# A change to a kernel

A Trainium2 kernel in raw Bass. Each change is traced through the code before it is run; then its result is given, and at the end why.

## The inputs

From the reference program:

~~~python
kernel_name = 'mk_rec_standalone_d1_rec_r8_9dac78'
~~~

The reference program's inputs, by name, type and shape:

~~~text
r_cont_feats: float32 [2048, 13]
r_cat_feats: int32 [2048, 26]
L0_rec_bias: float32 [1]
L0_rec_cat_t1: float32 [26, 12500]
L0_rec_cat_t2: float32 [26, 12500, 64]
L0_rec_cont_t1: float32 [13]
L0_rec_cont_t2: float32 [13, 64]
L0_rec_W1: float32 [2496, 1024]
L0_rec_b1: float32 [1024]
L0_rec_g1: float32 [1024]
L0_rec_be1: float32 [1024]
L0_rec_W2: float32 [1024, 512]
L0_rec_b2: float32 [512]
L0_rec_g2: float32 [512]
L0_rec_be2: float32 [512]
L0_rec_W3: float32 [512, 1]
L0_rec_b3: float32 [1]
~~~

## The kernel

This version passes the check below.

~~~python
from contextlib import ExitStack
import concourse.bass as bass
from concourse import mybir
BATCH, CAT, CONT, VOCAB, DIM = 2048, 26, 13, 12500, 64
H1, H2 = 1024, 512
P = 128
EPS = 1e-5
TILES = BATCH // P
BT = 2
BLOCKS = TILES // BT
BC = BT * P
KT = CAT // 2
ROW = DIM + 1
PAIR = 2 * ROW
C1 = H1 // P
C2 = H2 // P
ACC_BANKS = C1 * BC // 512
TP = 3
CONT_KT = -(-CONT // 2)
NB2 = 512
LEAD = 2
ONE_AHEAD, CAUGHT_UP = 3, 7
AHEAD = 3
AHEAD_FIRST = 5
ADDED_BY_PE = 3
N2 = BATCH // NB2
EMPTY = 1
NORM_PARTS = [(0, 1), (1, 2), (2, 4), (4, 6), (6, 8)]
FM_STEPS = 7
ADDED_EARLY = 8
PAR = 2 * C1 + 4 * C2 + 2
CROWS = CONT + 1
def build(nc, table, cat, cont_t, cont_tab, cont_diag, w1, w2, b1_row, params, out):
    f32, f32r = mybir.dt.float32, mybir.dt.float32r
    i32, bf16 = mybir.dt.int32, mybir.dt.bfloat16
    ACT, ALU, AX = mybir.ActivationFunctionType, mybir.AluOpType, mybir.AxisListType
    ds = bass.ds
    base = -(-nc.sbuf_base // 32) * 32
    cursor = [base]
    def place(name, shape, dtype, size=4):
        n = size
        for d in shape[1:]:
            n *= d
        t = nc.alloc_sbuf_tensor_at(name, shape, dtype, offset=cursor[0])
        cursor[0] += -(-n // 32) * 32
        assert cursor[0] <= nc.sbuf_usable_end, (name, cursor[0])
        return t
    w1_at = cursor[0]
    w1_sb = place("w1_sb", [P, KT, H1], f32)
    h1 = place("h1", [P, C1, BATCH], f32)
    emb = place("emb", [P, BT, KT * PAIR], f32)
    x_sb = place("x_sb", [P, KT, BC], f32)
    w2raw = place("w2raw", [P, C1, H2], f32)
    w2hi = place("w2hi", [P, C1, H2], f32r)
    w2lo = place("w2lo", [P, C1, H2], f32r)
    m_sb = place("m_sb", [CROWS, H1], f32)
    cont_sb = place("cont_sb", [CROWS, BC], f32)
    cont_sq = place("cont_sq", [CONT, BC], f32)
    ctab = place("ctab", [CONT, ROW], f32)
    ctab_sq = place("ctab_sq", [CONT, DIM], f32)
    cnorm = place("cnorm", [CONT, 1], f32)
    diag = place("diag", [P, CONT_KT * CONT], f32)
    idx_all = place("idx_all", [P, (TILES + BT) * CAT], i32)
    idx_off = place("idx_off", [P, CAT], i32)
    idx_now = place("idx_now", [P, BT, CAT], i32)
    ident = place("ident", [P, P], f32)
    par = place("par", [P, PAR], f32)
    junk = place("junk", [P, P], bf16, 2)
    misc_sb = place("misc_sb", [P, BT, ROW + 1], f32)
    last_tot = place("last_tot", [P, BT, PAIR], f32)
    last_add = place("last_add", [P, BT, PAIR], f32)
    ssum = place("ssum", [P, BT, DIM], f32)
    ssum_sq = place("ssum_sq", [P, BT, DIM], f32)
    lin0 = place("lin0", [P, BT], f32)
    lin1 = place("lin1", [P, BT], f32)
    lin = place("lin", [P, TILES], f32)
    ssq = place("ssq", [P, TILES], f32)
    esq = place("esq", [P, TILES, KT], f32)
    eps = place("eps", [P, 1], f32)
    warm = place("warm", [P, 1], f32)
    stats1 = place("stats1", [P, C1, BLOCKS, 6], f32)
    mv1 = place("mv1", [P, C1, 2], f32)
    bn1 = place("bn1", [P, 5, C1], f32)
    kt_bytes = H1 * 4
    hhi = nc.alloc_sbuf_tensor_at("hhi", [P, C1, NB2], f32r, offset=w1_at)
    hlo = nc.alloc_sbuf_tensor_at("hlo", [P, C1, NB2], f32r, offset=w1_at + 4 * kt_bytes)
    hfull = nc.alloc_sbuf_tensor_at("hfull", [P, 2, NB2], f32, offset=w1_at + 8 * kt_bytes)
    cursor[0] = w1_at + 9 * kt_bytes
    esq_sum = place("esq_sum", [P, TILES], f32)
    fm_a = place("fm_a", [P, TILES], f32)
    fm_b = place("fm_b", [P, TILES], f32)
    fm = place("fm", [P, TILES], f32)
    stats2 = place("stats2", [P, C2, N2, 6], f32)
    mv2 = place("mv2", [P, C2, 2], f32)
    bn2 = place("bn2", [P, 6, C2], f32)
    prob = place("prob", [TILES, P, 2], f32)
    ones = place("ones", [P, 2 * TILES], f32)
    w3_last = place("w3_last", [P, 2 * TILES], f32)
    out_shift = place("out_shift", [P, 1], f32)
    raw = h1[:, :, :].rearrange("p c (s n) -> p (c s) n", n=H1)
    STD, RSTD, SCALE, MEAN_SCALE, SHIFT, MEAN = range(6)
    g1, be1 = (par[:, i * C1:(i + 1) * C1] for i in range(2))
    b2, g2, be2, w3 = (par[:, 2 * C1 + i * C2:2 * C1 + (i + 1) * C2] for i in range(4))
    bias_col, b3_col = par[:, PAR - 2:PAR - 1], par[:, PAR - 1:PAR]
    with ExitStack() as ctx:
        bank = [ctx.enter_context(nc.psum_tensor(f"bank{i}", [P, 512], f32)) for i in range(8)]
        acc = [bank[q // 2][:, q % 2 * BC:q % 2 * BC + BC] for q in (0, *range(2, C1), 1)]
        tp = [bank[ACC_BANKS + i][:, 0:BC] for i in range(TP)]
        z = bank[4][0:TILES, 0:P]
        misc = bank[ACC_BANKS][:, BC:BC + BT * 128].rearrange("p (j c) -> p j c", j=BT)
        tot = bank[ACC_BANKS + TP][:, 0:BT * PAIR].rearrange("p (j c) -> p j c", j=BT)
        def sem(name):
            return ctx.enter_context(nc.semaphore(name))
        idx_first, idx_in, par_in, diag_in, ctab_in = sem("idx_first"), sem("idx_in"), sem("par_in"), sem("diag_in"), sem("ctab_in")
        b1_in, cont_ones = sem("b1_in"), sem("cont_ones")
        wc_in = [sem(f"wc_in{j}") for j in range(CONT_KT)]
        w1_in = [sem(f"w1_in{k}") for k in range(KT)]
        cont_in = sem("cont_in")
        off_made, ident_zero, ident_made = sem("off_made"), sem("ident_zero"), sem("ident_made")
        idx_step = sem("idx_step")
        idx_ready = sem("idx_ready")
        gathered = [sem(f"gathered{k}") for k in range(KT)]
        slot_open = sem("slot_open")
        m_done, m_ready = sem("m_done"), sem("m_ready")
        cnorm_ready, cont_sq_ready, cont_used = sem("cnorm_ready"), sem("cont_sq_ready"), sem("cont_used")
        transposed, x_ready = sem("transposed"), sem("x_ready")
        acc_full, last_full = sem("acc_full"), sem("last_full")
        acc_free = [sem(f"acc_free{m}") for m in range(ACC_BANKS)]
        squared, summed = sem("squared"), sem("summed")
        misc_full, misc_read = sem("misc_full"), sem("misc_read")
        fm_step = sem("fm_step")
        stats1_done, mean1_ready = sem("stats1_done"), sem("mean1_ready")
        std1_ready, norm1_ready = sem("std1_ready"), sem("norm1_ready")
        norm_step = sem("norm_step")
        eps_ready = sem("eps_ready")
        w2_in, w2hi_ready, w2_ready = sem("w2_in"), sem("w2hi_ready"), sem("w2_ready")
        h_high, h_full, h_split = sem("h_high"), sem("h_full"), sem("h_split")
        h_used = [sem(f"h_used{k}") for k in range(C1 - 1)]
        acc2_full, acc2_free = sem("acc2_full"), sem("acc2_free")
        stats2_done, mean2_ready = sem("stats2_done"), sem("mean2_ready")
        std2_ready, norm2_ready = sem("std2_ready"), sem("norm2_ready")
        fin_step = sem("fin_step")
        out2_ready, u_ready = sem("out2_ready"), sem("u_ready")
        ones_ready, shift_ready = sem("ones_ready"), sem("shift_ready")
        strip_zero = sem("strip_zero")
        fm_ready, z_done, prob_ready, neg_ready = (
            sem("fm_ready"), sem("z_done"), sem("prob_ready"), sem("neg_ready"))
        out_done = sem("out_done")
        def x_done(b, k):
            return b * KT + (k + 1 + TP)
        def tp_free(b, k):
            if k >= TP:
                return x_done(b, k - TP)
            return b * KT + (k if k else TP)
        def bank2(n, m):
            return bank[(n + 1) % 2 * C2 + m][:, :]
        HELD = [(0, C1 - 1)] + [(2 * m - 1, 2 * m) for m in range(1, ACC_BANKS)]
        LAST_AT = [0, 1, 1, 2, 2, 3, 3, 4]
        W2_AT = {k: k - LEAD for k in range(LEAD, C1 + LEAD)}
        NEXT_AT = {1: 0, 3: 1}
        CLOSE = {1: (1, 2), 2: (2, 2), 3: (1, 2), 4: (1, 2), 5: (1, 2)}
        CLOSE.update({k: (3, 1) for k in (0, *range(6, KT))})
        block = ctx.enter_context(nc.Block())
        @block.sync
        def _(sp):
            first = BT * CAT
            sp.dma_start(idx_all[:, 0:first], cat[:, 0:first]).then_inc(idx_first, 16)
            sp.dma_start(idx_all[:, first:TILES * CAT], cat[:, first:]).then_inc(idx_in, 16)
            rows = w1[CAT * DIM:, :]
            for j in range(CONT_KT):
                held = min(P, CONT * DIM - j * P)
                sp.dma_start(raw[0:held, j, :], rows[j * P:j * P + held, :]).then_inc(wc_in[j], 16)
            sp.wait_ge(cont_ones, 1)
            sp.dma_start(cont_sb[0:CONT, :], cont_t[:, 0:BC]).then_inc(cont_in, 16)
            for k in range(KT):
                sp.dma_start(w1_sb[:, k, :], w1[k * P:(k + 1) * P, :]).then_inc(w1_in[k], 16)
            with sp.Fori(1, BLOCKS) as b:
                sp.wait_ge(cont_used, b + EMPTY)
                sp.dma_start(cont_sb[0:CONT, :], cont_t[:, ds(b * BC, BC)]).then_inc(cont_in, 16)
            for k in range(C1):
                sp.dma_start(w2raw[:, k, :], w2[k * P:(k + 1) * P, :]).then_inc(w2_in, 16)
            sp.wait_ge(neg_ready, 1)
            sp.wait_ge(prob_ready, 1)
            sp.dma_start(out, prob[:, :, :].rearrange("p t c -> p (t c)")).then_inc(out_done, 16)
            sp.wait_ge(out_done, 16)
        @block.gpsimd
        def _(pool):
            nc.gpsimd.iota(idx_off[:, :], pattern=[[VOCAB, CAT]], base=0,
                           channel_multiplier=0).then_inc(off_made, 1)
            nc.gpsimd.memset(ident[:, :], 1.0).then_inc(ident_zero, 1)
            pool.wait_ge(ident_zero, 1)
            nc.gpsimd.affine_select(out=ident[:, :], in_=ident[:, :], compare_op=ALU.is_equal, fill=0.0,
                                    base=0, pattern=[[-1, P]], channel_multiplier=1).then_inc(ident_made, 1)
            def slot_rows(k, g):
                j, half = divmod(g, 2)
                at = k * PAIR + half * ROW
                f = 2 * k + half
                nc.gpsimd.indirect_dma_start(
                    out=emb[:, j, at:at + ROW], out_offset=None, in_=table,
                    in_offset=bass.IndirectOffsetOnAxis(ap=idx_now[:, j, f:f + 1], axis=0),
                ).then_inc(gathered[k], 16)
            def wait_transposed(b, k):
                pool.wait_ge(transposed, b * KT + (KT + k + 1))
            def gather(b, ahead, close):
                for k in range(KT):
                    wait_transposed(b, k - ahead)
                    pool.wait_ge(idx_ready, b * KT + (k + 1))
                    pool.sem_inc(slot_open, 1)
                    for g in range(2 * BT):
                        if k in close and close[k][0] == g:
                            wait_transposed(b, k - close[k][1])
                            pool.sem_inc(slot_open, 1)
                        slot_rows(k, g)
            gather(0, AHEAD_FIRST, {})
            with pool.Fori(1, BLOCKS - 1) as b:
                gather(b, AHEAD, CLOSE)
            gather(BLOCKS - 1, AHEAD, {})
        @block.scalar
        def _(act):
            act.dma_start(diag[:, :], cont_diag).then_inc(diag_in, 16)
            act.dma_start(ctab[:, :], cont_tab).then_inc(ctab_in, 16)
            act.dma_start(par[:, :], params).then_inc(par_in, 16)
            act.dma_start(m_sb[CONT:CROWS, :], b1_row).then_inc(b1_in, 16)
            for free in acc_free:
                act.sem_inc(free, EMPTY)
            act.sem_inc(squared, BT * KT)
            act.sem_inc(x_ready, TP)
            act.wait_ge(ctab_in, 16)
            nc.scalar.activation(ctab_sq[:, :], ctab[:, 0:DIM], ACT.Square,
                                 accum_out=cnorm[:, :]).then_inc(cnorm_ready, 1)
            act.wait_ge(m_done, 1)
            for half in range(2):
                nc.scalar.activation(m_sb[0:CONT, half * 512:(half + 1) * 512], bank[half][0:CONT, :],
                                     ACT.Copy).then_inc(m_ready, 1)
            act.wait_ge(par_in, 16)
            def x_copy(b, k):
                act.wait_ge(transposed, (b + 1) * KT + (k + 1))
                nc.scalar.activation(x_sb[:, k, :], tp[k % TP], ACT.Copy).then_inc(x_ready, 1)
            def square(b, k):
                act.wait_ge(gathered[k], 16 * 2 * BT * (b + 1))
                for j in range(BT):
                    act.wait_ge(squared, (b + 1) * (BT * KT) + (BT * k + j))
                    nc.scalar.activation(junk[:, :], emb[:, j, k * PAIR + 1:k * PAIR + 1 + P], ACT.Square,
                                         accum_out=esq[:, ds(b * BT + j, 1), k]).then_inc(squared, 1)
            def copy_sums(b, m):
                first, second = HELD[m]
                nc.scalar.activation(h1[:, first:second + 1:second - first, ds(b * BC, BC)],
                                     bank[m][:, :].rearrange("p (c n) -> p c n", n=BC),
                                     ACT.Copy).then_inc(acc_free[m], 1)
            def sums_out(b, m):
                act.wait_ge(acc_full, b * ACC_BANKS + (m + 1 + EMPTY))
                copy_sums(b, m)
            def last_sums_out(m):
                act.wait_ge(stats1_done, C1 * (BLOCKS - 1) + HELD[m][1] + 1)
                copy_sums(BLOCKS - 1, m)
            def cont_squares(b):
                act.wait_ge(cont_in, 16 * (b + 1))
                nc.scalar.activation(cont_sq[:, :], cont_sb[0:CONT, :], ACT.Square).then_inc(cont_sq_ready, 1)
            cont_squares(0)
            for k in range(LEAD):
                square(0, k)
                x_copy(0, k)
            with act.Fori(0, BLOCKS - 1) as b:
                for k in range(LEAD, KT):
                    square(b, k)
                    x_copy(b, k)
                    if k == KT // 2:
                        cont_squares(b + 1)
                for m in range(ACC_BANKS):
                    sums_out(b, m)
                    if m in NEXT_AT:
                        square(b + 1, NEXT_AT[m])
                        x_copy(b + 1, NEXT_AT[m])
            b = BLOCKS - 1
            for k in range(LEAD, KT):
                x_copy(b, k)
                if k < ADDED_EARLY:
                    square(b, k)
                if k in W2_AT:
                    i = W2_AT[k]
                    act.wait_ge(w2_in, 16 * C1)
                    nc.scalar.activation(w2hi[:, i, :], w2raw[:, i, :], ACT.Copy).then_inc(w2hi_ready, 1)
            act.wait_ge(eps_ready, 1)
            nc.scalar.activation(warm[:, :], eps[:, :], ACT.Sqrt)
            def std(bn, mv, lo, hi, mean_ready, std_ready):
                act.wait_ge(mean_ready, hi)
                nc.scalar.activation(bn[:, STD, lo:hi], mv[:, lo:hi, 1], ACT.Sqrt,
                                     bias=eps[:, :]).then_inc(std_ready, 1)
            def std1(part_no):
                std(bn1, mv1, *NORM_PARTS[part_no], mean1_ready, std1_ready)
            def hidden_high(n, k):
                src = h1[:, k, n * NB2:(n + 1) * NB2]
                if n >= 1:
                    if k < C1 - 1:
                        act.wait_ge(h_used[k], n)
                    else:
                        act.wait_ge(acc2_full, n * C2)
                nc.scalar.activation(hhi[:, k, :], src, ACT.Relu, bias=bn1[:, SHIFT, k:k + 1],
                                     scale=bn1[:, SCALE, k:k + 1]).then_inc(h_high, 1)
            def hidden_full(n, k):
                i = n * C1 + k
                if i >= 2:
                    act.wait_ge(h_split, i - 1)
                nc.scalar.activation(hfull[:, i % 2, :], h1[:, k, n * NB2:(n + 1) * NB2], ACT.Relu,
                                     bias=bn1[:, SHIFT, k:k + 1],
                                     scale=bn1[:, SCALE, k:k + 1]).then_inc(h_full, 1)
            def sums2_out(n, m):
                act.wait_ge(stats2_done, n * C2 + m + 1)
                nc.scalar.activation(h1[:, m, n * NB2:(n + 1) * NB2], bank2(n, m), ACT.Identity,
                                     bias=b2[:, m:m + 1]).then_inc(acc2_free, 1)
            std1(0)
            act.wait_ge(norm1_ready, 1)
            hidden_high(0, 0)
            std1(1)
            hidden_full(0, 0)
            act.wait_ge(norm1_ready, 2)
            hidden_high(0, 1)
            hidden_full(0, 1)
            std1(2)
            last_sums_out(1)
            act.wait_ge(norm1_ready, 3)
            hidden_high(0, 2)
            hidden_full(0, 2)
            last_sums_out(2)
            std1(3)
            hidden_high(0, 3)
            hidden_full(0, 3)
            act.wait_ge(norm1_ready, 4)
            hidden_high(0, 4)
            hidden_full(0, 4)
            std1(4)
            last_sums_out(3)
            hidden_high(0, 5)
            hidden_full(0, 5)
            last_sums_out(0)
            act.wait_ge(norm1_ready, 5)
            for k in range(6, C1):
                hidden_high(0, k)
                hidden_full(0, k)
            for k in range(ADDED_EARLY, KT):
                square(b, k)
            for n in range(1, N2):
                for k in range(C1):
                    hidden_high(n, k)
                    hidden_full(n, k)
                for m in range(C2):
                    sums2_out(n - 1, m)
            def out2(m, n):
                act.wait_ge(acc2_free, (N2 - 1) * C2 + (m + 1 if n == N2 - 1 else 0))
                x = h1[:, m, n * NB2:(n + 1) * NB2]
                nc.scalar.activation(x, x, ACT.Relu, bias=bn2[:, SHIFT, m:m + 1],
                                     scale=bn2[:, SCALE, m:m + 1]).then_inc(out2_ready, 1)
            for m in range(C2 - 1):
                std(bn2, mv2, m, m + 1, mean2_ready, std2_ready)
                sums2_out(N2 - 1, m)
                act.wait_ge(norm2_ready, m + 1)
                for n in range(N2):
                    out2(m, n)
            m = C2 - 1
            std(bn2, mv2, m, m + 1, mean2_ready, std2_ready)
            act.wait_ge(norm2_ready, m + 1)
            for n in range(N2 - 1):
                out2(m, n)
            act.wait_ge(shift_ready, 1)
            nc.scalar.activation(h1[:, m, (N2 - 1) * NB2:], bank2(N2 - 1, m), ACT.Relu, bias=out_shift[:, :],
                                 scale=bn2[:, SCALE, m:m + 1]).then_inc(out2_ready, 1)
            nc.scalar.activation(warm[:, :], eps[:, :], ACT.Sigmoid)
            act.wait_ge(z_done, 1)
            nc.scalar.activation(prob[:, :, 1], z, ACT.Sigmoid).then_inc(prob_ready, 1)
        @block.vector
        def _(dve):
            for free in (misc_read, fm_step):
                dve.sem_inc(free, EMPTY)
            dve.sem_inc(summed, KT)
            nc.vector.memset(eps[:, :], EPS).then_inc(eps_ready, 1)
            nc.vector.memset(idx_all[:, TILES * CAT:], 0)
            nc.vector.memset(cont_sb[:, :], 1.0).then_inc(cont_ones, 1)
            count = [0]
            def counted(ins):
                count[0] += 1
                ins.then_inc(idx_step, 1)
                dve.wait_ge(idx_step, count[0])
            SCRATCH_KT = 4
            def find_rows(t0, t1, to):
                cols = slice(t0 * CAT, t1 * CAT)
                x = idx_all[:, cols]
                w = emb[:, 1, SCRATCH_KT * PAIR:][:, cols]
                counted(nc.vector.tensor_scalar(w, x, 0, VOCAB, ALU.is_lt, ALU.mult))
                counted(nc.vector.tensor_tensor(w, w, x, ALU.add))
                counted(nc.vector.tensor_scalar(w, w, 0, VOCAB - 1, ALU.max, ALU.min))
                dve.wait_ge(off_made, 1)
                counted(nc.vector.tensor_tensor(to,
                                                w.rearrange("p (t f) -> p t f", f=CAT),
                                                idx_off[:, :].unsqueeze(1).to_broadcast([P, t1 - t0, CAT]),
                                                ALU.add))
            def stage_indices(k, first_tile):
                src = idx_all[:, :].rearrange("p (t f) -> p t f", f=CAT)
                nc.vector.tensor_copy(idx_now[:, :, 2 * k:2 * k + 2],
                                      src[:, ds(first_tile, BT), 2 * k:2 * k + 2]).then_inc(idx_ready, 1)
            dve.wait_ge(idx_first, 16)
            find_rows(0, BT, idx_now[:, :, :])
            dve.sem_inc(idx_ready, SCRATCH_KT)
            dve.wait_ge(idx_in, 16)
            find_rows(BT, TILES, idx_all[:, BT * CAT:TILES * CAT].rearrange("p (t f) -> p t f", f=CAT))
            dve.sem_inc(idx_ready, KT - SCRATCH_KT)
            def add_up(b, k):
                rows = emb[:, :, k * PAIR:(k + 1) * PAIR]
                dve.wait_ge(gathered[k], 16 * 2 * BT * (b + 1))
                if k == 0:
                    nc.vector.tensor_copy(tot, rows).then_inc(summed, 1)
                else:
                    dve.wait_ge(summed, (b + 1) * KT + k)
                    nc.vector.tensor_tensor(tot, rows, tot, ALU.add).then_inc(summed, 1)
            def keep_misc(b):
                dve.wait_ge(misc_full, b + 1)
                dve.wait_ge(x_ready, x_done(b, 0))
                nc.vector.tensor_copy(misc_sb[:, :, :], misc[:, :, 0:ROW + 1]).then_inc(misc_read, 1)
            def fm_terms(b, tot):
                def done_steps(n):
                    dve.wait_ge(fm_step, FM_STEPS * b + (n + EMPTY))
                dve.wait_ge(misc_read, b + (1 + EMPTY))
                nc.vector.tensor_tensor(ssum[:, :, :], tot[:, :, 1:1 + DIM], misc_sb[:, :, 0:DIM],
                                        ALU.add).then_inc(fm_step, 1)
                nc.vector.tensor_tensor(lin0[:, :], tot[:, :, 0], misc_sb[:, :, DIM],
                                        ALU.add).then_inc(fm_step, 1)
                done_steps(2)
                nc.vector.tensor_tensor(ssum[:, :, :], tot[:, :, 1 + DIM:1 + P], ssum[:, :, :],
                                        ALU.add).then_inc(fm_step, 1)
                nc.vector.tensor_tensor(lin1[:, :], tot[:, :, PAIR - 1], lin0[:, :], ALU.add).then_inc(fm_step, 1)
                done_steps(4)
                nc.vector.tensor_tensor(ssum_sq[:, :, :], ssum[:, :, :], ssum[:, :, :],
                                        ALU.mult).then_inc(fm_step, 1)
                nc.vector.scalar_tensor_tensor(out=lin[:, ds(b * BT, BT)], in0=misc_sb[:, :, DIM + 1],
                                               scalar=-0.5, in1=lin1[:, :], op0=ALU.mult,
                                               op1=ALU.add).then_inc(fm_step, 1)
                done_steps(6)
                nc.vector.tensor_reduce(ssq[:, ds(b * BT, BT)], ssum_sq[:, :, :], AX.X,
                                        ALU.add).then_inc(fm_step, 1)
            def stats(b, m):
                dve.wait_ge(acc_free[m], b + (1 + EMPTY))
                for c in HELD[m]:
                    nc.vector.bn_stats(stats1[:, c, ds(b, 1), :].rearrange("p b s -> p (b s)"),
                                       h1[:, c, ds(b * BC, BC)]).then_inc(stats1_done, 1)
            def start_block(b, k):
                add_up(b, k)
                stage_indices(k, (b + 1) * BT)
                if k == 0:
                    keep_misc(b)
            for k in range(LEAD):
                start_block(0, k)
            with dve.Fori(0, BLOCKS - 1) as b:
                for k in range(LEAD, KT):
                    add_up(b, k)
                    stage_indices(k, (b + 1) * BT)
                dve.wait_ge(summed, (b + 2) * KT)
                fm_terms(b, tot)
                for m in range(ACC_BANKS):
                    stats(b, m)
                    if m in NEXT_AT:
                        start_block(b + 1, NEXT_AT[m])
            b = BLOCKS - 1
            for k in range(LEAD, KT):
                if k < ADDED_EARLY:
                    add_up(b, k)
                if k == ADDED_EARLY - 1:
                    dve.wait_ge(summed, (b + 1) * KT + ADDED_EARLY)
                    nc.vector.tensor_copy(last_tot[:, :, :], tot).then_inc(summed, 1)
                if k in W2_AT:
                    i = W2_AT[k]
                    dve.wait_ge(w2hi_ready, i + 1)
                    nc.vector.tensor_tensor(w2lo[:, i, :], w2raw[:, i, :], w2hi[:, i, :].bitcast(f32),
                                            ALU.subtract).then_inc(w2_ready, 1)
            steps = [0]
            def chained(ins):
                steps[0] += 1
                ins.then_inc(norm_step, 1)
                dve.wait_ge(norm_step, steps[0])
            def norm(bn, mv, bias, g, be, lo, hi, std_ready, part_no, norm_ready):
                mean, one = mv[:, lo:hi, 0], hi - lo == 1
                if bias is not None:
                    chained(nc.vector.tensor_tensor(bn[:, MEAN, lo:hi], mean, bias[:, lo:hi], ALU.add))
                    mean = bn[:, MEAN, lo:hi]
                dve.wait_ge(std_ready, part_no + 1)
                chained(nc.vector.reciprocal(bn[:, RSTD, lo:hi], bn[:, STD, lo:hi]))
                scaled = nc.vector.tensor_tensor(bn[:, SCALE, lo:hi], g[:, lo:hi], bn[:, RSTD, lo:hi], ALU.mult)
                if one:
                    steps[0] += 1
                    scaled.then_inc(norm_step, 1)
                    chained(nc.vector.scalar_tensor_tensor(
                        out=bn[:, MEAN_SCALE, lo:hi], in0=bn[:, RSTD, lo:hi], scalar=g[:, lo:hi],
                        in1=mean, op0=ALU.mult, op1=ALU.mult))
                else:
                    chained(scaled)
                    chained(nc.vector.tensor_tensor(bn[:, MEAN_SCALE, lo:hi], mean,
                                                    bn[:, SCALE, lo:hi], ALU.mult))
                nc.vector.tensor_tensor(bn[:, SHIFT, lo:hi], be[:, lo:hi], bn[:, MEAN_SCALE, lo:hi],
                                        ALU.subtract).then_inc(norm_ready, 1)
            def last_stats(c):
                dve.wait_ge(last_full, LAST_AT[c] + 1)
                nc.vector.bn_stats(stats1[:, c, b, :], acc[c]).then_inc(stats1_done, 1)
            def mean1(c):
                dve.wait_ge(stats1_done, C1 * b + c + 1)
                nc.vector.bn_aggr(mv1[:, c, :],
                                  stats1[:, c, :, :].rearrange("p b s -> p (b s)")).then_inc(mean1_ready, 1)
            def norm1(part_no):
                lo, hi = NORM_PARTS[part_no]
                dve.wait_ge(mean1_ready, hi)
                norm(bn1, mv1, None, g1, be1, lo, hi, std1_ready, part_no, norm1_ready)
            def h_low(n, k):
                i = n * C1 + k
                dve.wait_ge(h_full, i + 1)
                nc.vector.tensor_tensor(hlo[:, k, :], hfull[:, i % 2, :], hhi[:, k, :].bitcast(f32),
                                        ALU.subtract).then_inc(h_split, 1)
            def statistics2(n, m):
                dve.wait_ge(acc2_full, n * C2 + m + 1)
                nc.vector.bn_stats(stats2[:, m, n, :], bank2(n, m)).then_inc(stats2_done, 1)
            last_stats(0)
            mean1(0)
            norm1(0)
            last_stats(1)
            mean1(1)
            last_stats(2)
            norm1(1)
            last_stats(3)
            mean1(2)
            mean1(3)
            h_low(0, 0)
            h_low(0, 1)
            norm1(2)
            last_stats(4)
            last_stats(5)
            mean1(4)
            mean1(5)
            h_low(0, 2)
            last_stats(6)
            last_stats(7)
            mean1(6)
            mean1(7)
            norm1(3)
            h_low(0, 3)
            norm1(4)
            for k in range(4, C1):
                h_low(0, k)
            for i, strip in enumerate((ones, w3_last)):
                nc.vector.memset(strip[:, :], 0.0).then_inc(strip_zero, 1)
                dve.wait_ge(strip_zero, i + 1)
            nc.vector.memset(ones[:, TILES:TILES + 1], 1.0).then_inc(ones_ready, 1)
            nc.vector.tensor_copy(w3_last[:, TILES:TILES + 1], w3[:, C2 - 1:]).then_inc(ones_ready, 1)
            rows = emb[:, :, :].rearrange("p j (k c) -> p j c k", c=PAIR)[:, :, :, ADDED_EARLY:KT]
            chained(nc.vector.tensor_reduce(last_add[:, :, :], rows, AX.X, ALU.add))
            chained(nc.vector.tensor_tensor(last_tot[:, :, :], last_tot[:, :, :], last_add[:, :, :], ALU.add))
            fm_terms(b, last_tot)
            dve.wait_ge(fm_step, FM_STEPS * BLOCKS + EMPTY)
            dve.wait_ge(squared, (BLOCKS + 1) * BT * KT)
            chained(nc.vector.tensor_reduce(esq_sum[:, :], esq[:, :, :], AX.X, ALU.add))
            chained(nc.vector.tensor_tensor(fm_a[:, :], ssq[:, :], esq_sum[:, :], ALU.subtract))
            chained(nc.vector.scalar_tensor_tensor(out=fm_b[:, :], in0=fm_a[:, :], scalar=0.5, in1=lin[:, :],
                                                   op0=ALU.mult, op1=ALU.add))
            nc.vector.tensor_scalar(fm[:, :], fm_b[:, :], bias_col, b3_col, ALU.add, ALU.add).then_inc(fm_ready, 1)
            for n in range(1, N2):
                for k in range(C1):
                    h_low(n, k)
                for m in range(C2):
                    statistics2(n - 1, m)
            def weighted(m, n):
                dve.wait_ge(out2_ready, m * N2 + n + 1)
                cols = slice(n * NB2, (n + 1) * NB2)
                u, x, w = h1[:, 0, cols], h1[:, m, cols], w3[:, m:m + 1]
                if m == 0:
                    nc.vector.tensor_scalar(u, x, w, None, ALU.mult).then_inc(u_ready, 1)
                else:
                    dve.wait_ge(u_ready, (m - 1) * N2 + n + 1)
                    nc.vector.scalar_tensor_tensor(out=u, in0=x, scalar=w, in1=u, op0=ALU.mult,
                                                   op1=ALU.add).then_inc(u_ready, 1)
            def mean2(m):
                dve.wait_ge(stats2_done, (N2 - 1) * C2 + m + 1)
                nc.vector.bn_aggr(mv2[:, m, :],
                                  stats2[:, m, :, :].rearrange("p n s -> p (n s)")).then_inc(mean2_ready, 1)
                dve.wait_ge(mean2_ready, m + 1)
            for m in range(C2):
                statistics2(N2 - 1, m)
                mean2(m)
                norm(bn2, mv2, b2, g2, be2, m, m + 1, std2_ready, m, norm2_ready)
                if m < C2 - 1:
                    for n in range(N2 - (m == C2 - 2)):
                        weighted(m, n)
            dve.wait_ge(norm2_ready, C2)
            scale, shift = bn2[:, SCALE, m:m + 1], bn2[:, SHIFT, m:m + 1]
            nc.vector.scalar_tensor_tensor(out=out_shift[:, :], in0=scale, scalar=b2[:, m:m + 1], in1=shift,
                                           op0=ALU.mult, op1=ALU.add).then_inc(shift_ready, 1)
            weighted(m - 1, N2 - 1)
            for n in range(ADDED_BY_PE, N2):
                weighted(m, n)
            dve.wait_ge(prob_ready, 1)
            nc.vector.tensor_scalar(prob[:, :, 0], prob[:, :, 1], -1.0, 1.0, ALU.mult, ALU.add).then_inc(neg_ready, 1)
        @block.tensor
        def _(pe):
            for free in (cont_used, acc_full):
                pe.sem_inc(free, EMPTY)
            pe.sem_inc(transposed, KT)
            pe.wait_ge(diag_in, 16)
            for j in range(CONT_KT):
                pe.wait_ge(wc_in[j], 16)
                rows = P if 2 * j + 1 < CONT else DIM
                for half in range(2):
                    done = nc.tensor.matmul(bank[half][0:CONT, :], diag[0:rows, j * CONT:(j + 1) * CONT],
                                            raw[0:rows, j, half * 512:(half + 1) * 512],
                                            start=(j == 0), stop=(j == CONT_KT - 1))
            done.then_inc(m_done, 1)
            pe.wait_ge(ident_made, 1)
            pe.wait_ge(ctab_in, 16)
            pe.wait_ge(cnorm_ready, 1)
            pe.wait_ge(m_ready, 2)
            pe.wait_ge(b1_in, 16)
            def transpose(b, k):
                s = k % TP
                if k == TP:
                    pe.wait_ge(misc_read, b + (1 + EMPTY))
                pe.wait_ge(gathered[k], 16 * 2 * BT * (b + 1))
                pe.wait_ge(x_ready, tp_free(b, k))
                for j in range(BT):
                    done = nc.tensor.transpose(tp[s][:, j * P:(j + 1) * P],
                                               emb[:, j, k * PAIR + 1:k * PAIR + 1 + P], ident[:, :])
                done.then_inc(transposed, 1)
            def x_wait(b, k):
                pe.wait_ge(x_ready, x_done(b, k))
                pe.wait_ge(w1_in[k], 16)
            def product(k, c, stop=False):
                return nc.tensor.matmul(acc[c], w1_sb[:, k, c * P:(c + 1) * P], x_sb[:, k, :], start=False,
                                        stop=stop, skip_group_check=True)
            def multiply(b, k):
                x_wait(b, k)
                for c in range(C1):
                    if k == KT - 1 and c == C1 - 1:
                        pe.wait_ge(stats1_done, C1 * (BLOCKS - 1) + 1)
                    done = product(k, c, k == KT - 1)
                    if k == KT - 1 and c in (0, 2, 4, 6, 7):
                        done.then_inc(last_full, 1)
            def finish(b):
                for k in range(KT - LEAD, KT):
                    x_wait(b, k)
                for m in range(ACC_BANKS):
                    for k in range(KT - LEAD, KT):
                        for c in HELD[m]:
                            done = product(k, c, k == KT - 1)
                    done.then_inc(acc_full, 1)
                    if m in NEXT_AT:
                        if NEXT_AT[m] == 0:
                            misc_products(b + 1)
                        transpose(b + 1, NEXT_AT[m])
            def misc_products(b):
                pe.wait_ge(cont_in, 16 * (b + 1))
                pe.wait_ge(x_ready, tp_free(b, 0))
                pe.wait_ge(cont_sq_ready, b + 1)
                for j in range(BT):
                    cols = slice(j * P, (j + 1) * P)
                    nc.tensor.matmul(misc[:, j, 0:ROW], cont_sb[0:CONT, cols], ctab[:, :], start=True, stop=True)
                    done = nc.tensor.matmul(misc[:, j, ROW:ROW + 1], cont_sq[:, cols], cnorm[:, :],
                                            start=True, stop=True)
                done.then_inc(misc_full, 1)
            def continuous(b):
                for m in range(ACC_BANKS):
                    pe.wait_ge(acc_free[m], b + EMPTY)
                    for c in HELD[m]:
                        done = nc.tensor.matmul(acc[c], m_sb[:, c * P:(c + 1) * P], cont_sb[:, :],
                                                start=(c == HELD[m][0]), stop=False, skip_group_check=True)
                done.then_inc(cont_used, 1)
            misc_products(0)
            for k in range(LEAD):
                transpose(0, k)
            with pe.Fori(0, BLOCKS - 1) as b:
                continuous(b)
                for k in range(LEAD, KT):
                    transpose(b, k)
                    multiply(b, k - LEAD)
                finish(b)
            b = BLOCKS - 1
            continuous(b)
            done = 0
            for k in range(LEAD, KT):
                transpose(b, k)
                behind = LEAD if k < ONE_AHEAD else 1 if k < CAUGHT_UP else 0
                for i in range(done, k + 1 - behind):
                    multiply(b, i)
                done = k + 1 - behind
            terms = ((w2hi, hhi), (w2lo, hhi), (w2hi, hlo))
            def products(n, k, m, which):
                cols = slice(m * P, (m + 1) * P)
                for i in which:
                    w, x = terms[i]
                    done = nc.tensor.matmul(bank2(n, m), w[:, k, cols], x[:, k, :],
                                            start=(k == 0 and i == 0), stop=(k == C1 - 1 and i == 2))
                if k == C1 - 1 and i == 2:
                    done.then_inc(acc2_full, 1)
                return done
            pe.wait_ge(summed, BLOCKS * KT + ADDED_EARLY + 1)
            for n in range(N2 - 1):
                if n == 1:
                    for m in range(ACC_BANKS):
                        pe.wait_ge(acc_free[m], BLOCKS + EMPTY)
                if n >= 2:
                    pe.wait_ge(acc2_free, (n - 1) * C2)
                for k in range(C1):
                    pe.wait_ge(h_high, n * C1 + k + 1)
                    pe.wait_ge(w2_ready, k + 1)
                    for m in range(C2):
                        products(n, k, m, (0, 1))
                    pe.wait_ge(h_split, n * C1 + k + 1)
                    for m in range(C2):
                        done = products(n, k, m, (2,))
                    if k < C1 - 1:
                        done.then_inc(h_used[k], 1)
            n = N2 - 1
            pe.wait_ge(acc2_free, (n - 1) * C2)
            for m in range(C2):
                for k in range(C1):
                    if m == 0:
                        pe.wait_ge(h_split, n * C1 + k + 1)
                    products(n, k, m, (0, 1, 2))
            def z_parts(m, n, strip, stop=False):
                for t in range(n * NB2 // P, (n + 1) * NB2 // P):
                    done = nc.tensor.matmul(z, strip[:, TILES - t:2 * TILES - t], h1[:, m, t * P:(t + 1) * P],
                                            start=False, stop=stop, skip_group_check=True)
                return done
            pe.wait_ge(acc2_free, (N2 - 1) * C2)
            pe.wait_ge(ones_ready, 2)
            pe.wait_ge(fm_ready, 1)
            nc.tensor.matmul(z, fm[:, :], ident[:, :], start=True, stop=False, skip_group_check=True)
            for n in range(ADDED_BY_PE):
                pe.wait_ge(u_ready, (C2 - 2) * N2 + n + 1)
                z_parts(0, n, ones)
            m = C2 - 1
            for n in range(ADDED_BY_PE):
                pe.wait_ge(out2_ready, m * N2 + n + 1)
                z_parts(m, n, w3_last, True)
            for n in range(ADDED_BY_PE, N2):
                pe.wait_ge(u_ready, m * N2 + n + 1 - ADDED_BY_PE)
                done = z_parts(0, n, ones, True)
            done.then_inc(z_done, 1)
def kernel(**inputs):
    import numpy as np
    import concourse.bacc as bacc
    from concourse.bass_utils import run_bass_kernel_spmd
    x = {k.replace("L0_rec_", ""): np.asarray(v) for k, v in inputs.items()}
    table = np.empty((CAT, VOCAB, ROW), np.float32)
    table[0::2, :, 0], table[0::2, :, 1:] = x["cat_t1"][0::2], x["cat_t2"][0::2]
    table[1::2, :, DIM], table[1::2, :, :DIM] = x["cat_t1"][1::2], x["cat_t2"][1::2]
    cat = np.ascontiguousarray(x["r_cat_feats"].reshape(TILES, P, CAT).transpose(1, 0, 2).reshape(P, TILES * CAT))
    cont_t = np.ascontiguousarray(x["r_cont_feats"].T)
    cont_tab = np.concatenate([x["cont_t2"], x["cont_t1"][:, None]], axis=1)
    cont_diag = np.zeros((P, CONT_KT, CONT), np.float32)
    for f in range(CONT):
        cont_diag[(f % 2) * DIM:(f % 2 + 1) * DIM, f // 2, f] = x["cont_t2"][f]
    cols = [x[n].reshape(-1, P).T for n in ("g1", "be1", "b2", "g2", "be2", "W3")]
    cols += [np.broadcast_to(x[n].reshape(1, 1), (P, 1)) for n in ("bias", "b3")]
    arrays = {
        "table": table.reshape(CAT * VOCAB, ROW), "cat": cat, "cont_t": cont_t, "cont_tab": cont_tab,
        "cont_diag": cont_diag.reshape(P, CONT_KT * CONT), "w1": x["W1"], "w2": x["W2"],
        "b1_row": x["b1"].reshape(1, H1),
        "params": np.concatenate(cols, axis=1),
    }
    arrays = {f"in_{k}": np.ascontiguousarray(v) for k, v in arrays.items()}
    nc = bacc.Bacc("TRN2", target_bir_lowering=False, num_devices=1)
    args = [nc.dram_tensor(k, v.shape, mybir.dt.from_np(v.dtype), kind="ExternalInput").ap()
            for k, v in arrays.items()]
    out = nc.dram_tensor("out", (BATCH, 2), mybir.dt.float32, kind="ExternalOutput").ap()
    build(nc, *args, out.rearrange("(t p) c -> t (p c)", p=P))
    r = run_bass_kernel_spmd(nc, [arrays], core_ids=[0])
    return r.results[0]["out"]
~~~

## The check

Each version is built for the chip and then run in the instruction-level simulator with its race detector on. The run must end, and the outputs must be finite and agree with the reference within bounds. A version can fail by a data race, a semaphore race, a deadlock, NaN or inf, wrong values, a read of memory that it has not written, or a refusal by the build. The simulator fills memory that was never written with NaN and refuses most reads of bytes that still belong to an earlier tile.

## Change 1, to the kernel above

~~~diff
--- before.py
+++ after.py
@@ -120,6 +120,7 @@
         idx_step = sem("idx_step")
         idx_ready = sem("idx_ready")
         gathered = [sem(f"gathered{k}") for k in range(KT)]
+        last_rows = sem("last_rows")
         slot_open = sem("slot_open")
         m_done, m_ready = sem("m_done"), sem("m_ready")
         cnorm_ready, cont_sq_ready, cont_used = sem("cnorm_ready"), sem("cont_sq_ready"), sem("cont_used")
@@ -191,17 +192,17 @@
             pool.wait_ge(ident_zero, 1)
             nc.gpsimd.affine_select(out=ident[:, :], in_=ident[:, :], compare_op=ALU.is_equal, fill=0.0,
                                     base=0, pattern=[[-1, P]], channel_multiplier=1).then_inc(ident_made, 1)
-            def slot_rows(k, g):
+            def slot_rows(k, g, landed):
                 j, half = divmod(g, 2)
                 at = k * PAIR + half * ROW
                 f = 2 * k + half
                 nc.gpsimd.indirect_dma_start(
                     out=emb[:, j, at:at + ROW], out_offset=None, in_=table,
                     in_offset=bass.IndirectOffsetOnAxis(ap=idx_now[:, j, f:f + 1], axis=0),
-                ).then_inc(gathered[k], 16)
+                ).then_inc(landed, 16)
             def wait_transposed(b, k):
                 pool.wait_ge(transposed, b * KT + (KT + k + 1))
-            def gather(b, ahead, close):
+            def gather(b, ahead, close, last=False):
                 for k in range(KT):
                     wait_transposed(b, k - ahead)
                     pool.wait_ge(idx_ready, b * KT + (k + 1))
@@ -210,11 +211,11 @@
                         if k in close and close[k][0] == g:
                             wait_transposed(b, k - close[k][1])
                             pool.sem_inc(slot_open, 1)
-                        slot_rows(k, g)
+                        slot_rows(k, g, last_rows if last and k == KT - 1 and g >= BT else gathered[k])
             gather(0, AHEAD_FIRST, {})
             with pool.Fori(1, BLOCKS - 1) as b:
                 gather(b, AHEAD, CLOSE)
-            gather(BLOCKS - 1, AHEAD, {})
+            gather(BLOCKS - 1, AHEAD, {}, True)
         @block.scalar
         def _(act):
             act.dma_start(diag[:, :], cont_diag).then_inc(diag_in, 16)
@@ -236,8 +237,14 @@
             def x_copy(b, k):
                 act.wait_ge(transposed, (b + 1) * KT + (k + 1))
                 nc.scalar.activation(x_sb[:, k, :], tp[k % TP], ACT.Copy).then_inc(x_ready, 1)
-            def square(b, k):
-                act.wait_ge(gathered[k], 16 * 2 * BT * (b + 1))
+            def last_x_copy(j):
+                act.wait_ge(transposed, (BLOCKS + 1) * KT + j)
+                cols = slice(j * P, (j + 1) * P)
+                nc.scalar.activation(x_sb[:, KT - 1, cols], tp[(KT - 1) % TP][:, cols], ACT.Copy).then_inc(x_ready, 1)
+            def square(b, k, last=False):
+                if last:
+                    act.wait_ge(last_rows, 16 * BT)
+                act.wait_ge(gathered[k], 16 * (2 * BT * (b + 1) - (BT if last else 0)))
                 for j in range(BT):
                     act.wait_ge(squared, (b + 1) * (BT * KT) + (BT * k + j))
                     nc.scalar.activation(junk[:, :], emb[:, j, k * PAIR + 1:k * PAIR + 1 + P], ACT.Square,
@@ -272,7 +279,7 @@
                         square(b + 1, NEXT_AT[m])
                         x_copy(b + 1, NEXT_AT[m])
             b = BLOCKS - 1
-            for k in range(LEAD, KT):
+            for k in range(LEAD, KT - 1):
                 x_copy(b, k)
                 if k < ADDED_EARLY:
                     square(b, k)
@@ -280,8 +287,10 @@
                     i = W2_AT[k]
                     act.wait_ge(w2_in, 16 * C1)
                     nc.scalar.activation(w2hi[:, i, :], w2raw[:, i, :], ACT.Copy).then_inc(w2hi_ready, 1)
+            last_x_copy(0)
             act.wait_ge(eps_ready, 1)
             nc.scalar.activation(warm[:, :], eps[:, :], ACT.Sqrt)
+            last_x_copy(1)
             def std(bn, mv, lo, hi, mean_ready, std_ready):
                 act.wait_ge(mean_ready, hi)
                 nc.scalar.activation(bn[:, STD, lo:hi], mv[:, lo:hi, 1], ACT.Sqrt,
@@ -338,7 +347,7 @@
                 hidden_high(0, k)
                 hidden_full(0, k)
             for k in range(ADDED_EARLY, KT):
-                square(b, k)
+                square(b, k, k == KT - 1)
             for n in range(1, N2):
                 for k in range(C1):
                     hidden_high(n, k)
@@ -516,8 +525,8 @@
                 nc.vector.bn_stats(stats2[:, m, n, :], bank2(n, m)).then_inc(stats2_done, 1)
             last_stats(0)
             mean1(0)
+            last_stats(1)
             norm1(0)
-            last_stats(1)
             mean1(1)
             last_stats(2)
             norm1(1)
@@ -625,16 +634,44 @@
             def x_wait(b, k):
                 pe.wait_ge(x_ready, x_done(b, k))
                 pe.wait_ge(w1_in[k], 16)
-            def product(k, c, stop=False):
-                return nc.tensor.matmul(acc[c], w1_sb[:, k, c * P:(c + 1) * P], x_sb[:, k, :], start=False,
+            def product(k, c, stop=False, cols=slice(0, BC)):
+                return nc.tensor.matmul(acc[c][:, cols], w1_sb[:, k, c * P:(c + 1) * P], x_sb[:, k, cols], start=False,
                                         stop=stop, skip_group_check=True)
             def multiply(b, k):
                 x_wait(b, k)
                 for c in range(C1):
-                    if k == KT - 1 and c == C1 - 1:
+                    product(k, c)
+            def last_transpose(j):
+                b, k = BLOCKS - 1, KT - 1
+                if j == 0:
+                    pe.wait_ge(gathered[k], 16 * (2 * BT * (b + 1) - BT))
+                else:
+                    pe.wait_ge(last_rows, 16 * BT)
+                pe.wait_ge(x_ready, tp_free(b, k) if j == 0 else x_done(b, k))
+                nc.tensor.transpose(tp[k % TP][:, j * P:(j + 1) * P], emb[:, j, k * PAIR + 1:k * PAIR + 1 + P],
+                                    ident[:, :]).then_inc(transposed, 1)
+            def last_products():
+                b, k = BLOCKS - 1, KT - 1
+                tile = [slice(j * P, (j + 1) * P) for j in range(BT)]
+                x_wait(b, k - 1)
+                for c in range(C1):
+                    if c == C1 // 2:
+                        last_transpose(0)
+                    product(k - 1, c)
+                x_wait(b, k)
+                for c in (0, C1 - 1):
+                    product(k, c, False, tile[0])
+                last_transpose(1)
+                for c in (1, 2):
+                    product(k, c, False, tile[0])
+                pe.wait_ge(x_ready, x_done(b, k) + 1)
+                for c in range(C1):
+                    if 3 <= c < C1 - 1:
+                        product(k, c, False, tile[0])
+                    if c == C1 - 1:
                         pe.wait_ge(stats1_done, C1 * (BLOCKS - 1) + 1)
-                    done = product(k, c, k == KT - 1)
-                    if k == KT - 1 and c in (0, 2, 4, 6, 7):
+                    done = product(k, c, True, tile[1])
+                    if c in (0, 2, 4, 6, 7):
                         done.then_inc(last_full, 1)
             def finish(b):
                 for k in range(KT - LEAD, KT):
@@ -677,12 +714,13 @@
             b = BLOCKS - 1
             continuous(b)
             done = 0
-            for k in range(LEAD, KT):
+            for k in range(LEAD, KT - 1):
                 transpose(b, k)
                 behind = LEAD if k < ONE_AHEAD else 1 if k < CAUGHT_UP else 0
-                for i in range(done, k + 1 - behind):
+                for i in range(done, min(k + 1 - behind, KT - 2)):
                     multiply(b, i)
                 done = k + 1 - behind
+            last_products()
             terms = ((w2hi, hhi), (w2lo, hhi), (w2hi, hlo))
             def products(n, k, m, which):
                 cols = slice(m * P, (m + 1) * P)
@@ -700,16 +738,22 @@
                         pe.wait_ge(acc_free[m], BLOCKS + EMPTY)
                 if n >= 2:
                     pe.wait_ge(acc2_free, (n - 1) * C2)
-                for k in range(C1):
+                def high_products(k):
                     pe.wait_ge(h_high, n * C1 + k + 1)
                     pe.wait_ge(w2_ready, k + 1)
                     for m in range(C2):
                         products(n, k, m, (0, 1))
+                def low_products(k):
                     pe.wait_ge(h_split, n * C1 + k + 1)
                     for m in range(C2):
                         done = products(n, k, m, (2,))
                     if k < C1 - 1:
                         done.then_inc(h_used[k], 1)
+                high_products(0)
+                for k in range(1, C1):
+                    high_products(k)
+                    low_products(k - 1)
+                low_products(C1 - 1)
             n = N2 - 1
             pe.wait_ge(acc2_free, (n - 1) * C2)
             for m in range(C2):
~~~

### Trace

**Step 1. Hunks in order.**
- New semaphore `last_rows`.
- `slot_rows` takes its semaphore. In the last block, k = 12 with g = 2, 3 signals `last_rows` instead of `gathered[12]`.
- `last_x_copy(j)` copies one 128-column half of `tp[0]` (bank 4) to `x_sb[:, 12]`. `square` gains a `last` form.
- The ACT loop of the last block stops at k = 11; the two half copies go around the warming `Sqrt`.
- The late `square` of k = 12 uses the `last` form.
- On DVE, `last_stats(1)` moves ahead of `norm1(0)`.
- PE: `product` takes columns, `multiply` loses its last-k branch, and `last_transpose` and `last_products` are new.
- The PE loop of the last block stops at k = 11, with multiplies capped at 11.
- Second layer, n = 0..2: each low product runs after the next k's high products.

**Step 2. Gather counts.** g = 2j + half, so g = 0, 1 is tile 0 and g = 2, 3 is tile 1. Seven earlier blocks give `gathered[12]` 7·4·16 = 448, and the last adds 32, making 480. The waits ask 16·(32 − 2) = 480, the full total, so no subset of completions can meet them. `last_rows` receives 2·16 = 32, which equals `16 * BT`. Does some reader still wait for 512? `add_up` in the last block stops at k = 7, `square(b, 12)` passes `last=True`, and `transpose(b, 12)` is no longer called. None is left.

**Step 3. Who else reads tile 1 of k = 12?** `last_add` on DVE reduces `emb` over k = 8..12 with no gather wait of its own. Its order must come through others. DVE has passed `last_full` ≥ 5; the first of those increments sits on `product(k, 0, True, tile[1])`, after `x_wait + 1` = 108. That needs `last_x_copy(1)`, which needs `transposed` 118, from `last_transpose(1)`, which waits `last_rows` 32. Tile 0 goes through `last_transpose(0)`. The chain holds.

**Step 4. `transposed` and `x_ready`.** PE seeds `transposed` with 13; after (7, 11) it is 116. The two half transposes make 117 and 118, and `last_x_copy(j)` asks (8+1)·13 + j = 117, 118. `x_ready` starts at 3; x_done(7, 11) = 91 + 15 = 106, x_done(7, 12) = 107, and the second half gives 108. PE asks 106, 107 and `x_done(b, k) + 1` = 108. Each semaphore has one incrementing engine, in order, after its seed.

**Step 5. Bank 4.** Slot 12 % 3 = 0. `last_transpose(0)` waits tp_free(7, 12) = x_done(7, 9) = 104, the copy that emptied slot 0. Can the second transpose write bank 4 while ACT reads half 0? It waits 107, the increment of that very read. After it PE touches only banks 0..3 until 108 has been seen, so the second-layer writes to bank 4 come after ACT's second read. `keep_misc(7)` also reads bank 4, but transpose (7, 3) waited `misc_read`. The PSUM page of the Trainium skill keys collisions to bank and quadrant; none remains here.

**Step 6. `x_sb[:, 12]`.** Block 6's products read it in `finish(6)`. ACT writes half 0 after 117, on a PE instruction issued later; the Trainium skill's TensorE page has MATMULs finish in program order. While ACT writes columns 128..255, PE reads only `tile[0]`, columns 0..127. These are disjoint.

**Step 7. Which products run?** k = 2: i = 0. k = 3: i = 1, 2. Through k = 6, up to 5. k = 7: 6, 7. k = 10: range(10, min(11, 11)) gives 10. k = 11: range(11, 11) is empty. `last_products` then does 11 for all eight c. For 12, tile 0 covers c = 0, 7, then 1, 2, then 3..6 inside the loop; tile 1 covers 0..7. Every term is added exactly once.

**Step 8. Accumulator banks against DVE.** Bank 0 holds c = 0, 7; bank 1 holds 1, 2; bank 2 holds 3, 4; bank 3 holds 5, 6. After c = 0, tile 1, `last_full` = 1 and DVE reads bank 0; PE's next write there is c = 7, guarded by `stats1_done` 57, the end of `last_stats(0)`. Tile 0 of c = 7 went earlier. Increments at 2, 4, 6 close banks 1, 2, 3 after both halves, as tile 0 of 3 and 4 precedes the increment at 4. ACT's `last_sums_out` still waits for both statistics of its bank.

**Step 9. Flags.** Tile 0 columns end with `stop=False`. Does that spoil the read? `last_mm` acts as 0x0 per the skill's PSUM page, and `skip_group_check=True` is passed. The builder's handling of that argument is not printed; the values do not depend on it. No new `start` touches banks 0..3, so bits set by `continuous` and the earlier products make each half accumulate. The transposes may clear bits only in bank 4.

**Step 10. DVE move.** `last_stats(1)` waits `last_full` 2, set at c = 2. PE reaches that without any DVE wait beyond those already served; its wait for 57 comes later and `last_stats(0)` is ahead. `norm1(0)` still has `mean1_ready` 1, and `std1(0)` on ACT needs only that. No cycle arises.

**Step 11. ACT loop.** The W2_AT keys are 2..9 and early squares stop at 7, so cutting k = 12 loses only its `x_copy`, replaced by two halves. The `Sqrt` between them waits `eps_ready`, set at DVE's start. PE needs `last_x_copy(0)` before `last_transpose(1)`, and ACT has issued it by then.

**Step 12. Second layer order.** Per n: high 0, high 1, low 0, ..., high 7, low 6, low 7. `start` falls on high 0 and `stop` with `acc2_full` on low 7, the first and last writes of each bank. Does delaying low k deadlock? high(k+1) needs `hidden_high(n, k+1)`. ACT reaches it after `hidden_full(n, k)`, which waits only on DVE's `h_split`; `h_used[k+1]` ≥ n comes from n − 1, already finished on PE. At k = 7 the wait is `acc2_full` n·4, also from n − 1. `h_used[k]` still fires after low k, the last reader of `hlo[k]`, and after high k, PE's last reader of `hhi[k]`; DVE's read of `hhi[k]` in `h_low(n, k)` is covered by the `h_split` wait of low k. `h_low(n, k)` follows through `h_full`.

**Step 13. Overlay on `w1_sb`.** `hhi`, `hlo`, `hfull` and the small tiles occupy k rows 0..9. Their writers come after `last_full` 1 through `norm1_ready` or DVE order. Only rows 11 and 12 are read in `last_products`, and no overlay reaches them. The new slices keep partitions and are ordinary fp32 operands.

**Step 14. Weighing.** No fault has been found. The riskiest new access is the second half transpose into bank 4 while ACT empties the first half; `x_done(b, k)` in `last_transpose` closes it. What remains open is the builder's view of a half closed without `stop`. The expectation is a pass.

Verdict before the run: it passes the check (chance of passing: 92 in 100).

### Result

The version passed the check. It also gave the right result on a Trainium2 chip.

## Why change 1 passed

A near version failed with a data race:

~~~text
PsumBankConflict: PSUM bank conflict (core 0): DVE READ(bank1) and the earlier PE WRITE(bank1) both use PSUM bank 1, partitions 0-31, and nothing orders them: the earlier instruction is PE instruction #1149 and engine DVE is only synchronized with PE instructions through #1148.
Prior Instruction I-2757 :  PE Matmult out=[dt.float32@bank1_set+384:[[512, 128], [1, 128]]] in=[dt.float32@x_sb_52_set+3200:[[3328, 128], [1, 128]], dt.float32@w1_sb_49_set+12544:[[13312, 128], [1, 128]]] start_tensor_calc=False stop_tensor_calc=True tile_size=(128, 128) tile_position=(0, 0)  update:S[last_full]++1
[cut]
~~~

From that version to this one:

~~~diff
--- before.py
+++ after.py
@@ -157,5 +157,5 @@
             return bank[(n + 1) % 2 * C2 + m][:, :]
         HELD = [(0, C1 - 1)] + [(2 * m - 1, 2 * m) for m in range(1, ACC_BANKS)]
-        LAST_AT = [0, 1, 2, 3, 3, 4, 4, 5]
+        LAST_AT = [0, 1, 1, 2, 2, 3, 3, 4]
         W2_AT = {k: k - LEAD for k in range(LEAD, C1 + LEAD)}
         NEXT_AT = {1: 0, 3: 1}
@@ -672,5 +672,5 @@
                         pe.wait_ge(stats1_done, C1 * (BLOCKS - 1) + 1)
                     done = product(k, c, True, tile[1])
-                    if c in (0, 1, 2, 4, 6, 7):
+                    if c in (0, 2, 4, 6, 7):
                         done.then_inc(last_full, 1)
             def finish(b):
~~~

It could most easily have broken in the closing loop of `last_products`, where DVE starts reading accumulators while PE is still adding tile 1.

`acc[1]` and `acc[2]` are the two halves of bank 1. The PSUM skill page keys collisions to bank and 32-partition quadrant, reads against writes included, so disjoint columns give no protection. DVE may read either half only after PE's last write to that bank, unless the later write is held back by a wait on the reader.

`if c in (0, 2, 4, 6, 7)` increments `last_full` on PE's last write to each of banks 1, 2 and 3. With `LAST_AT = [0, 1, 1, 2, 2, 3, 3, 4]`, `last_stats(1)` waits for 2, which c = 2 supplies. Bank 0 is read after c = 0, and `stats1_done` 57 holds back c = 7.

The near version also incremented at c = 1 and let `last_stats(1)` start there. Its message shows a DVE read of bank 1 against a PE write at `bank1_set+384` that carries a `last_full` update. Element 384 is 256 + 128, that is c = 2, tile 1. DVE is synchronized only through #1148 and the write is #1149, which fits a wait met one matmul too early. The message as printed shows no DVE instruction, but the code leaves only `last_stats(1)`: in the near version `last_stats(2)` waits for 3, the update that write #1149 itself carries.

The trace in hindsight. The forecast was right. Step 8 decided it: it pairs c = 1, 2 in bank 1 and places the increments at 2, 4, 6 after both halves; the near version lost exactly this for bank 1. Recounted: 480 and 32 for the gathers, 116 to 118 for `transposed`, 106 to 108 for `x_ready`, 57 for `stats1_done`. Step 14 ranked the bank 4 transpose as riskiest; the near run broke at bank 1 instead. Step 9 left open how the builder treats a half ended with `stop=False`; the passing check shows that build and simulator accept it here, and the correct chip result shows the values hold there.

To carry over. When a change splits matmuls into column halves or moves a completion increment, list for each PSUM bank every PE write still to come, and check that a reader on another engine waits for the last of them or that the later write is held back by a wait on the reader.
